# A change to a kernel

A Trainium2 kernel in raw Bass. Each change is traced through the code before it is run; then its result is given, and at the end why.

## The kernel

This version passes the check below. Parts that the changes do not touch are left out, as marked.

~~~python
from contextlib import ExitStack
from itertools import zip_longest
import numpy as np
import concourse.bass as bass
from concourse import mybir
F32 = mybir.dt.float32
BF16 = mybir.dt.bfloat16
U8 = mybir.dt.uint8
ALU = mybir.AluOpType
ACT = mybir.ActivationFunctionType
AX_X = mybir.AxisListType.X
P = 128
BATCH, SEQ, D = 16, 64, 256
TOKENS = BATCH * SEQ
TILES = TOKENS // P
PER_TILE = P // SEQ
CTX = 256
CTX_TILE = PER_TILE * CTX
CHUNKS = D // P
BANK = 512
LN_EPS = 1e-5
NEG = float(np.finfo(np.float32).min)
WMAX = (7552, 8464)
LAYERS = [0, 1, 2, 3, 4, 5, 6, 7, 8, 9, 10, 11]
class Core:
# ... lines 26 to 31 stand in the diff
        self.xnT = self.sb(ctx, "xn_feat", [P, CHUNKS, TOKENS])
        self.ctxT = self.sb(ctx, "ctx_feat", [P, CHUNKS, BATCH * CTX])
        self.ident = self.sb(ctx, "ident", [P, P])
        self.hmask16 = self.sb(ctx, "hmask16", [P, 8])
        self.fold = self.sb(ctx, "fold", [P, SEQ])
# ... lines 37 to 40 left out
        self.weights = [self.sb(ctx, f"weights{i}", [P, WMAX[i]]) for i in range(2)]
        self.banks = ctx.enter_context(nc.psum_tensor("banks", [P, 8, BANK], F32))
    def sb(self, ctx, name, shape, dt=F32):
# ... lines 44 to 50 stand in the diff
        names = sorted(self.used)
        self.used = set()
        with self.nc.Block() as block:
            @block.sync
            def _(sp):
                for name in names:
                    sp.sem_clear(self.sems[name])
def linker(eng, sem, start=0):
    count = [start]
    def link(ins):
        count[0] += 1
        ins.then_inc(sem, 1)
        eng.wait_ge(sem, count[0])
    return link
def normalize(k, src=None, turn=True, scale=None, shift=None):
    src = k.x if src is None else src
    nc = k.nc
    with nc.Block() as block:
        @block.vector
        def _(dve):
            link = linker(dve, k.sem("dve_step"))
# ... lines 72 to 80 left out
            for h in range(2):
# ... lines 82 to 84 left out
                for t in range(4 * h, 4 * h + 4):
                    nc.vector.tensor_scalar(k.xn[:, t, :], src[:, t, :], k.meanvar[:, t, 0:1], k.rstd[:, t:t + 1],
                                            ALU.subtract, ALU.mult).then_inc(k.sem("xn_ready"), 1)
        @block.scalar
        def _(act):
# ... lines 90 to 93 left out
            for h in range(TILES // 4 if turn else 0):
                for c in range(CHUNKS):
                    act.wait_ge(k.sem("xnT_in_psum"), CHUNKS * h + c + 1)
                    out, raw = k.xnT[:, c, h * BANK:(h + 1) * BANK], k.banks[:, CHUNKS * h + c, :]
# ... lines 98 to 112 left out
def project(k, jobs, src=None, chunks=CHUNKS, tokens=TOKENS, then=None):
    nc = k.nc
    src = k.xnT if src is None else src
# ... lines 116 to 138 left out
            def _(dve):
                for n, (j, h) in enumerate(halves):
                    dve.wait_ge(k.sem("product_used"), n + 1)
                    then(jobs[j][2][:, h * BANK:(h + 1) * BANK])
# ... lines 143 to 152 left out
                nc.scalar.activation(e, e, ACT.Exp, scale=-1.0).then_inc(k.sem("exp_ready"), 1)
# ... lines 154 to 157 left out
        def _(pool):
            for n, (x, e, low) in enumerate(parts):
                pool.wait_ge(k.sem("rounded_ready"), n + 1)
                nc.gpsimd.tensor_tensor(low, e, low, ALU.subtract).then_inc(k.sem("low_ready"), 1)
# ... lines 162 to 164 left out
                dve.wait_ge(k.sem("exp_ready"), n + 1)
# ... lines 166 to 174 left out
    def __init__(self, k, ctx, keys, qchunks, kchunks, vfeat, head, pairs, scale, unroll, jobs, copied=False, topk=False, gated=False,
                 split=False):
        self.keys, self.qchunks, self.kchunks, self.head, self.scale = keys, qchunks, kchunks, head, scale
        self.vfeat, self.copied, self.topk, self.unroll, self.split = vfeat, copied, topk, unroll, split
# ... lines 179 to 187 left out
        self.rows = 2 * head
# ... lines 189 to 192 left out
        self.at = [[] for _ in range(n + self.fold_lag + 3)]
# ... lines 194 to 216 left out
        self.q_heads = k.sb(ctx, "q_heads", [P, bufs, qchunks, self.seqs, P // head * SEQ])
        self.kT = k.sb(ctx, "kT", [P, bufs, kchunks, self.seqs * keys]) if kchunks else None
        self.v = k.sb(ctx, "v", [P, bufs, self.seqs * self.kparts, vfeat])
        self.moving = k.sb(ctx, "unit_rows", [P, bufs, CHUNKS, self.seqs * keys])
        self.probs = k.sb(ctx, "probs", [P, 2, 4, keys])
        self.probsT = k.sb(ctx, "probsT", [P, 2, self.kparts, BANK])
        self.own = k.sb(ctx, "own_out", [P, 2, 4 * self.rows])
        self.factor = k.sb(ctx, "own_factor", [P, n, 4, 2])
        self.oT = k.sb(ctx, "oT", [P, min(2, unroll), qchunks, P])
        self.rowmax = k.sb(ctx, "rowmax", [P, n, 4])
        self.rowsum = k.sb(ctx, "rowsum", [P, n, 4])
        self.sum = k.sb(ctx, "branch", [P, D])
        self.keys_of = None
        self.oT_scale = self.oT_bias = None
    def score(self, k, g):
        flat = k.banks[:, 2 * (g % 2):2 * (g % 2) + 2, :].rearrange("p b n -> p (b n)")
        return flat[:, 0:4 * self.keys].rearrange("p (i n) -> p i n", i=4)
# ... lines 234 to 244 left out
    def bank(self, k, kind, j, i, h):
        return k.banks[:, self.bank_of(self.order.index((kind, j, i, h))), :]
    def wait_job(self, k, eng, kind, j, i, h):
        eng.wait_ge(k.sem("job_ready"), self.order.index((kind, j, i, h)) + 1)
# ... lines 249 to 254 left out
        before = [m for m in range(n) if self.bank_of(m) == self.bank_of(n)]
# ... lines 256 to 261 left out
                eng.wait_ge(k.sem("probsT_ready"), turned)
    def wait_turned_banks(self, k, eng, s):
        for bank in (4, 5):
# ... lines 265 to 287 left out
            pe.wait_ge(k.sem("own_ready"), g + 1)
# ... lines 289 to 299 left out
                pe.wait_ge(k.sem("probsT_ready"), g)
# ... lines 301 to 305 left out
            last.then_inc(k.sem("probs_turned"), 1)
# ... lines 307 to 313 left out
            pe.wait_ge(k.sem("q_heads_ready"), (u * a.seqs + ub) * a.qchunks + max(pair[0] for pair in pairs) + 1)
# ... lines 315 to 317 left out
                pe.wait_ge(k.sem("scores_copied" if a.copied else "exp_ready"), s - 1)
# ... lines 319 to 323 left out
            last.then_inc(k.sem("scores_ready"), 1)
# ... lines 325 to 329 left out
                pe.wait_ge(k.sem("values_ready"), (u + 1) * a.nv)
            pe.wait_ge(k.sem("probsT_ready"), g + 1)
# ... lines 332 to 339 left out
            last.then_inc(k.sem("out_ready"), 1)
# ... lines 341 to 353 left out
                act.wait_ge(k.sem("branch_read"), j - 1)
# ... lines 355 to 364 left out
            act.wait_ge(k.sem("probs_turned"), g + 1)
            if g >= 2:
                act.wait_ge(k.sem("out_ready"), g - 1)
            w = len(a.groups[g][4]) * P
            nc.scalar.copy(a.probsT[0:a.krows, g % 2, :, 0:w], a.turned(k)[0:a.krows, :, 0:w]).then_inc(k.sem("probsT_ready"), 1)
        run(a.slot(s, 2))
        if a.topk and s < n:
            act.wait_ge(k.sem("scores_ready"), s + 1)
            if s >= 2:
                act.wait_ge(k.sem("outside_ready"), s - 1)
            nc.scalar.copy(a.masked[:, s % 2, :, :], a.score(k, s)).then_inc(k.sem("scores_copied"), 1)
        g = s - a.exp_lag
        if 0 <= g < n:
            act.wait_ge(k.sem("rowmax_ready"), g + 1)
            if g >= 2:
                act.wait_ge(k.sem("probs_turned"), g - 1)
# ... lines 381 to 384 left out
            last.then_inc(k.sem("exp_ready"), 1)
        run(a.slot(s, 3))
def attend_dve(k, a, dve, link, job, mask=None):
# ... lines 388 to 402 left out
                dve.wait_ge(k.sem("scores_ready"), g + 1)
                if mask is not None:
                    if g >= 2:
                        dve.wait_ge(k.sem("probs_turned"), g - 1)
# ... lines 407 to 410 left out
                                        ALU.mult).then_inc(k.sem("rowmax_ready"), 1)
# ... lines 412 to 422 left out
            dve.wait_ge(k.sem("out_ready"), g + 1)
# ... lines 424 to 428 left out
                                    ALU.mult).then_inc(k.sem("own_ready"), 1)
# ... lines 430 to 438 left out
                                    m[:, :].unsqueeze(2).broadcast_to([P, n, SEQ]), ALU.mult).then_inc(k.sem("q_heads_ready"), 1)
# ... lines 440 to 446 left out
    rows = seqs * CTX // P
# ... lines 448 to 453 left out
        bank = a.bank(k, kind, j, i, h)
# ... lines 455 to 481 left out
                last = nc.tensor.matmul(bank[:, 0:17], a.oT[:, j % 2, c, :], w["wgate"][:, c, :], start=(c == 0), stop=(c == CHUNKS - 1))
# ... lines 483 to 485 left out
                last = nc.tensor.matmul(bank[:, 0:D], a.oT[:, j % 2, c, :], w["wo"][:, c, :], start=(c == 0), stop=(c == a.qchunks - 1))
# ... lines 487 to 493 left out
        rows, out = P, a.v[:, j % 2, i:i + BANK // width, h * BANK:h * BANK + width]
    else:
        width, rows = D, SEQ
        out = a.v[0:SEQ, j % 2, :, :]
    copy(out, a.bank(k, "v", j, i, h)[0:rows, :].rearrange("p (i w) -> p i w", w=width)).then_inc(k.sem("values_ready"), 1)
def act_jobs(k, a, bk, gate=None, values=False):
# ... lines 500 to 504 left out
                act.wait_ge(k.sem("q_heads_ready"), j * PER_TILE * a.qchunks)
# ... lines 506 to 517 left out
def dve_jobs(k, a, link, t, bo=None, factor=None, gate=None, factor_of=None, values=True):
# ... lines 519 to 531 left out
                nc.vector.tensor_tensor(a.sum[:, :], src, bo, ALU.add).then_inc(k.sem("branch_read"), 1)
                dve.wait_ge(k.sem("branch_read"), j + 1)
# ... lines 534 to 539 left out
                last.then_inc(k.sem("branch_read"), 1)
    return job
def pairs16():
    return [[(fc, fc, fc, 32 * j) for j in range(4)] for fc in range(CHUNKS)]
# ... lines 544 to 549 left out
        def _(sp):
            sp.dma_start(mask8[:, :], k.dram[name]).then_inc(k.sem("mask_loaded"), 16)
            sp.wait_ge(k.sem("mask_loaded"), 16)
    k.clear()
def context_attention(k, w, topk):
    nc = k.nc
    unroll = TILES
    with ExitStack() as ctx:
        a = Attention(k, ctx, CTX, CHUNKS, CHUNKS, D, 16, pairs16(), 0.25, unroll, context_jobs(CHUNKS, D), copied=topk, topk=topk)
        a.oT_bias = w["bv"]
        qT = k.xn[:, :, :].rearrange("p t d -> p (t d)").rearrange("p (c n) -> p c n", c=CHUNKS)
# ... lines 561 to 569 left out
        with nc.Fori(0, TILES // unroll) as t:
# ... lines 571 to 591 left out
                        nc.vector.tensor_scalar(a.rowmax[:, g, :], best[:, :, 0], -a.scale, None, ALU.mult).then_inc(k.sem("rowmax_ready"), 1)
# ... lines 593 to 597 left out
                dve.wait_ge(k.sem("exp_ready"), g + 1)
# ... lines 599 to 603 left out
            with nc.Block() as block:
                @block.gpsimd
                def _(pool):
# ... lines 607 to 616 left out
                    for s in range(len(a.groups) + 1):
# ... lines 618 to 627 left out
                            pool.wait_ge(k.sem("scores_copied"), s + 1)
# ... lines 629 to 635 left out
                        if s >= 1:
                            g = s - 1
                            pool.wait_ge(k.sem("topk_step"), 64 * (g + 1))
                            pool.wait_ge(k.sem("exp_ready"), g + 1)
                            nc.gpsimd.tensor_tensor(work[:, g % 2], a.masked[:, g % 2], work[:, g % 2],
                                                    ALU.subtract).then_inc(k.sem("outside_ready"), 1)
                @block.tensor
                def _(pe):
                    attend_pe(k, a, pe, projections(k, a, w, t, lambda j, c: k.ctxT[:, c, ctx_cols(j)]))
                @block.scalar
                def _(act):
                    attend_act(k, a, act, act_jobs(k, a, w["bk"], values=topk))
                @block.vector
                def _(dve):
                    link = linker(dve, k.sem("dve_step"))
                    best_keys.done = 0
                    attend_dve(k, a, dve, link, dve_jobs(k, a, link, t, w["bo"], values=not topk), best_keys if topk else None)
# ... lines 653 to 658 left out
def self_attention(k, w, a, qT, kT, mask=None, gates=None, factor_of=None, factor=None, bo=None):
    nc = k.nc
    unroll = a.unroll
    with nc.Fori(0, TILES // unroll) as t:
# ... lines 663 to 665 left out
        with nc.Block() as block:
            @block.gpsimd
            def _(pool):
                for j in range(unroll):
                    mask_queries(k, a, pool, j, lambda c, b: qT[:, c, bass.ds((t * unroll + j) * P + b * SEQ, SEQ)])
                    copy_rows(k, a, pool, j, k.xnT[:, :, bass.ds((t * unroll + j) * P, P)])
            @block.tensor
            def _(pe):
                attend_pe(k, a, pe, projections(k, a, w, t, None))
            @block.scalar
            def _(act):
                attend_act(k, a, act, act_jobs(k, a, None, gate=gates and gates[0]))
            @block.vector
            def _(dve):
                link = linker(dve, k.sem("dve_step"))
                jobs = dve_jobs(k, a, link, t, bo=bo, factor=factor,
                                gate=gates and (lambda dve, j: gates[1](dve, link, j)),
# ... lines 683 to 724 stand in the diff
        with nc.Block() as block:
            @block.scalar
            def _(act):
                for c in range(CHUNKS):
                    nc.scalar.activation(sq[:, c, :], qT[:, c, :], ACT.Square).then_inc(k.sem("squares_ready"), 1)
                for n, (c, h) in enumerate(parts):
                    act.wait_ge(k.sem("norm_in_psum"), n + 1)
# ... lines 732 to 778 stand in the diff
    unroll = TILES
    normalize(k, src=k.xn, scale=w["gamma"], shift=w["beta"])
    with ExitStack() as ctx:
        a = Attention(k, ctx, CTX, inner // P, inner // P, inner, 64, pairs64(inner // P, False), 0.125, unroll,
# ... lines 783 to 785 left out
        with nc.Block() as block:
            @block.scalar
            def _(act):
                nc.scalar.activation(opening[:, :], w["gate"], ACT.Tanh)
        with nc.Fori(0, TILES // unroll) as t:
            def ctx_cols(u):
                return bass.ds((t * a.units + u) * CTX, CTX)
            with nc.Block() as block:
                @block.gpsimd
                def _(pool):
                    for u in range(a.units):
                        if u:
                            copy_rows(k, a, pool, u, k.ctxT[:, :, ctx_cols(u)])
                        pool.wait_ge(k.sem("queries_ready"), 2 * (u // PER_TILE + 1))
# ... lines 800 to 803 left out
                def _(pe):
                    attend_pe(k, a, pe, projections(k, a, w, t, lambda u, c: k.ctxT[:, c, ctx_cols(u)],
                                                    lambda j, c: k.xnT[:, c, bass.ds((t * unroll + j) * P, P)]))
                @block.scalar
                def _(act):
                    attend_act(k, a, act, act_jobs(k, a, None))
                @block.vector
                def _(dve):
                    link = linker(dve, k.sem("dve_step"))
                    attend_dve(k, a, dve, link, dve_jobs(k, a, link, t, w["bo"], factor=opening[:, 0:1]))
            k.clear()
BUILDERS |= {1: layer1_attn, 2: layer2_ffn, 3: layer3_xattn}
def layout_attention(g, out):
    a = "L0_attn_"
    later = (np.arange(SEQ)[None, :] > (np.arange(P) % SEQ)[:, None]) * np.float32(NEG)
    out[1] = dict(wq=_mat(g[a + "W_q"].T), wk=_mat(g[a + "W_k"].T), wv=_mat(g[a + "W_v"].T), wo=_mat(g[a + "W_o"].T),
                  beta=_col(np.repeat(g[a + "beta_param"], 16)), causal=later.astype(np.float32))
# ... lines 821 to 827 stand in the diff
    a = "L1_xattn_"
    kv = g[a + "w_kv"]
    out[3] = dict(wq=_mat(g[a + "w_q"]), wk=_mat(kv[:, :1024]), wv=_mat(kv[:, 1024:]), wo=_mat(g[a + "w_out"]),
                  gamma=_col(g[a + "ln_gamma"]), beta=_col(g[a + "ln_beta"]), bo=_row(g[a + "b_out"]), gate=_row(g[a + "gate"]))
def rms_inverse(k, ones, src, squares, inv, chunks, scale_rows):
    nc = k.nc
    with nc.Block() as block:
        @block.gpsimd
        def _(pool):
            for n in range(chunks):
                if n >= 2:
                    pool.wait_ge(k.sem("sumsq_ready"), n - 1)
                cols = src[:, :, n * BANK:(n + 1) * BANK]
                nc.gpsimd.tensor_tensor(squares[:, n % 2, :, :], cols, cols, ALU.mult).then_inc(k.sem("squares_ready"), 1)
        @block.scalar
        def _(act):
            for n in range(chunks):
                act.wait_ge(k.sem("sumsq_ready"), n + 1)
                nc.scalar.activation(inv[:, n * BANK:(n + 1) * BANK], k.banks[:, n % 4, :], ACT.Sqrt, bias=scale_rows["eps"],
                                     scale=1.0 / D).then_inc(k.sem("rms_ready"), 1)
        @block.tensor
        def _(pe):
            for n in range(chunks):
                pe.wait_ge(k.sem("squares_ready"), n + 1)
# ... lines 852 to 857 left out
        def _(dve):
            for n in range(chunks):
                cols = slice(n * BANK, (n + 1) * BANK)
                dve.wait_ge(k.sem("rms_ready"), n + 1)
                nc.vector.reciprocal(inv[:, cols], inv[:, cols]).then_inc(k.sem("inverse_ready"), 1)
# ... lines 863 to 867 left out
def rotate(k, straight, swapped, cos, sin, batch, n):
    nc = k.nc
    with nc.Block() as block:
        @block.gpsimd
        def _(pool):
            for c in range(straight.shape[1]):
                v = swapped[:, c, :].rearrange("p (b q) -> p b q", q=n)
                nc.gpsimd.tensor_tensor(v, v, sin.unsqueeze(1).broadcast_to([P, batch, n]), ALU.mult).then_inc(k.sem("sine_ready"), 1)
# ... lines 876 to 885 left out
def layer9_xattn(k, w):
# ... lines 887 to 889 left out
    with ExitStack() as ctx:
        a = Attention(k, ctx, CTX, CHUNKS, 0, P, 64, pairs64(CHUNKS, True), 0.125, unroll, context_jobs(0, P), copied=True)
        qT = k.xn[:, :, :].rearrange("p t d -> p (t d)").rearrange("p (c n) -> p c n", c=CHUNKS)
        kT = k.sb(ctx, "kT_all", [P, 1, keys_all])
# ... lines 894 to 899 left out
            def _(sp):
                sp.dma_start(mask8[:, :], k.dram["mask_last"]).then_inc(k.sem("mask_loaded"), 16)
                sp.wait_ge(k.sem("mask_loaded"), 16)
            @block.vector
            def _(dve):
                nc.vector.memset(eps[:, :], 1e-6)
                nc.vector.tensor_scalar(gain[:, :], w["rms"], 1.0, None, ALU.add)
# ... lines 907 to 929 left out
                                            ALU.add).then_inc(k.sem("scores_copied"), 1)
                    dve.wait_ge(k.sem("scores_copied"), g + 1)
# ... lines 932 to 941 left out
                            pool.wait_ge(k.sem("scores_copied"), a.per_tile * (j - 1))
# ... lines 943 to 947 left out
                def _(pe):
                    attend_pe(k, a, pe, projections(k, a, w, t, None))
                @block.scalar
                def _(act):
                    attend_act(k, a, act, act_jobs(k, a, None))
                @block.vector
                def _(dve):
                    link = linker(dve, k.sem("dve_step"))
                    attend_dve(k, a, dve, link, dve_jobs(k, a, link, t), mask(link))
# ... lines 957 to 965 left out
    xq, xqT, hq, hqT, ident, x_turned, h_turned = buf
# ... lines 967 to 1006 left out
                link = linker(act, k.sem("act_step"))
# ... lines 1008 to 1022 left out
                link = linker(dve, k.sem("dve_step"))
# ... lines 1024 to 1064 left out
            def _(act):
                nc.scalar.copy(ident[:, :], k.ident[:, :])
            @block.tensor
            def _(pe):
                pe.wait_ge(k.sem("abs_ready"), 1)
                nc.tensor.matmul(k.banks[:, 1, 0:2], w["ones"], tot[:, :], start=True, stop=True).then_inc(k.sem("total_ready"), 1)
# ... lines 1071 to 1106 left out
        def finish(dve, link, t, j):
            nc.vector.scalar_tensor_tensor(work[:, 0:D], k.banks[:, 4, 0:D], sc[:, j % 2, 6:7], w["b2"], ALU.mult, ALU.add).then_inc(k.sem("added"), 1)
            dve.wait_ge(k.sem("added"), j + 1)
            link(nc.vector.tensor_tensor(k.x[:, t, :], k.x[:, t, :], work[:, 0:D], ALU.add))
# ... lines 1111 to 1131 left out
            def _(pe):
                pe.wait_ge(k.sem("abs_ready"), 1)
                nc.tensor.matmul(k.banks[:, 1, 0:2], w["ones"], tot[:, :], start=True, stop=True).then_inc(k.sem("total_ready"), 1)
# ... lines 1135 to 1167 left out
        def finish(dve, link, t, j):
            nc.vector.tensor_tensor(k.x[:, t, :], k.x[:, t, :], k.banks[:, 4, 0:D], ALU.add).then_inc(k.sem("added"), 1)
        two_layers(k, F32, TILES, x_act, x_dve, h_act, lambda *_: None, h_dve, finish, w1, w2,
                   (xq, xqT, hq, hqT, k.ident[:, :], k.banks[:, 5, :], k.banks[:, 0:2, :].rearrange("p b n -> p (b n)")))
PROTOS, RANK = 32, 16
# ... lines 1173 to 1348 left out
STATES = 16
# ... lines 1350 to 1362 left out
        def _(dve):
            link = linker(dve, k.sem("dve_step"))
            for t in range(TILES):
                dve.wait_ge(k.sem("tile_ready"), t + 1)
                evacuate(dve, link, t, k.banks[:, t % 2, 0:D])
# ... lines 1368 to 1390 left out
        def _(act):
            for c, (_, out, _, _, tmp) in enumerate(items):
                act.wait_ge(k.sem("taps_done"), n * (ntaps - 1) + c + 1)
                nc.scalar.activation(out, tmp, ACT.Silu)
# ... lines 1395 to 1414 left out
        def _(act):
            nc.scalar.activation(neg_a[:, :, :], a_log, ACT.Exp).then_inc(k.sem("a_ready"), 1)
        @block.gpsimd
        def _(pool):
            nc.gpsimd.memset(decay[:, :, :], 0.0)
# ... lines 1420 to 1525 left out
        def finish(dve, link, t, psum):
            nc.vector.tensor_tensor(k.x[:, t, :], k.x[:, t, :], psum, ALU.add).then_inc(k.sem("tile_used"), 1)
# ... lines 1528 to 1534 left out
            def _(pool):
                nc.gpsimd.tensor_copy(s[:, :, :], k.xn[:, :, :])
# ... lines 1537 to 1557 left out
                def _(dve):
                    nc.vector.tensor_tensor(u[:, :, :], u[:, :, :], z[:, :, :], ALU.mult)
# ... lines 1560 to 1566 left out
            def _(dve):
                link = linker(dve, k.sem("dve_step"))
                for op, row in ((ALU.mult, w["mg"]), (ALU.add, w["mb"])):
                    link(nc.vector.tensor_tensor(k.xn[:, :, :], k.xn[:, :, :], row.unsqueeze(1).broadcast_to([P, TILES, D]), op))
                nc.vector.tensor_tensor(s[:, :, :], s[:, :, :], k.xn[:, :, :], ALU.add)
# ... lines 1572 to 1601 left out
DH = 4
HD = D // DH
# ... lines 1604 to 1611 left out
        def _(pool):
            nc.gpsimd.memset(eps, 1e-6).then_inc(k.sem("eps_ready"), 1)
            for n, (x, s) in enumerate(parts):
                pool.wait_ge(k.sem("inverse_ready"), n + 1)
                nc.gpsimd.tensor_tensor(x, x, s, ALU.mult)
# ... lines 1617 to 1625 left out
        def _(pe):
            for n, (x, s) in enumerate(parts):
                pe.wait_ge(k.sem("squares_ready"), n + 1)
                nc.tensor.matmul(k.banks[:, n, :], same64, s, start=True, stop=True).then_inc(k.sem("sums_in_psum"), 1)
        @block.vector
        def _(dve):
            for n, (x, s) in enumerate(parts):
                dve.wait_ge(k.sem("norm_ready"), n + 1)
                nc.vector.reciprocal(s, s).then_inc(k.sem("inverse_ready"), 1)
# ... lines 1635 to 1655 left out
                def _(pool):
                    nc.gpsimd.tensor_tensor(kb[:, :, :], kk[:, :, :], vb[:, :, :], ALU.mult).then_inc(k.sem("kb_ready"), 1)
                    pool.wait_ge(k.sem("kb_ready"), 1)
                    nc.gpsimd.tensor_tensor(vb[:, :, :], v[:, :, :], vb[:, :, :], ALU.mult)
# ... lines 1660 to 1707 left out
                def _(act):
                    for n in range(4):
                        act.wait_ge(k.sem("mix_ready"), n + 1)
                        nc.scalar.copy(mixed[:, n // 2, (n % 2) * BANK:(n % 2 + 1) * BANK], k.banks[:, n, :])
# ... lines 1712 to 1723 left out
def delta_tiles(k, ctx, w, sources):
# ... lines 1725 to 1748 left out
    def heads(bank, width):
        return B[:, bank, 0:DH * width].rearrange("p (h n) -> p h n", h=DH)
# ... lines 1751 to 1759 left out
    with nc.Fori(0, TILES // unroll) as t:
        def cols(j):
            return bass.ds((t * unroll + j) * P, P)
        with nc.Block() as block:
# ... lines 1764 to 1956 left out
            def _(dve):
# ... lines 1958 to 1991 left out
                def mix(j):
# ... lines 1993 to 2028 left out
                    dst = k.x[:, t * unroll + j, :]
# ... lines 2030 to 2034 left out
def layout_delta(g, out):
# ... lines 2036 to 2048 left out
    for h in range(DH):
        for r0 in range(0, 192, 64):
            row = 192 * h + r0
# ... lines 2052 to 2061 left out
def build(nc, dram, places, layers):
    with ExitStack() as ctx:
        k = Core(nc, ctx, dram)
        loaded = ctx.enter_context(nc.semaphore("weights_loaded"))
        first = ctx.enter_context(nc.semaphore("first_loads"))
        rest = ctx.enter_context(nc.semaphore("rest_loads"))
        stored = ctx.enter_context(nc.semaphore("out_stored"))
        with nc.Block() as block:
            @block.sync
            def _(sp):
                sp.dma_start(k.x[:, :, :], dram["x"].rearrange("(t c) s d -> (c s) t d", c=PER_TILE)).then_inc(first, 16)
                sp.dma_start(k.ident[:, :], dram["ident"]).then_inc(first, 16)
                for name, table in (("hmask16", k.hmask16), ("hmask64", k.hmask64), ("fold", k.fold)):
                    sp.dma_start(table[:, :], dram[name]).then_inc(rest, 16)
                n = dram[f"w{layers[0]}"].shape[1]
                sp.dma_start(k.weights[layers[0] % 2][:, 0:n], dram[f"w{layers[0]}"]).then_inc(loaded, 16)
                sp.dma_start(k.ctxT[:, :, :], dram["ctxT"].rearrange("(c p) n -> p c n", p=P)).then_inc(rest, 16)
# ... lines 2079 to 2084 stand in the diff
                def _(sp):
                    sp.wait_ge(loaded, 16 * (i + 1))
                    if i == 0:
# ... lines 2088 to 2092 left out
            for name, (at, shape) in places[layer].items():
                size = int(np.prod(shape[1:]))
                v = k.weights[layer % 2][0:shape[0], at:at + size]
                if len(shape) == 3:
# ... lines 2097 to 2102 stand in the diff
                sp.dma_start(dram["out"].rearrange("(t c) s d -> (c s) t d", c=PER_TILE), k.x[:, :, :]).then_inc(stored, 16)
                sp.wait_ge(stored, 16)
def _mat(w):
    w = np.asarray(w)
    return np.ascontiguousarray(w.reshape(-1, P, w.shape[1]).transpose(1, 0, 2)) if w.shape[0] >= P else w[:, None, :]
def _col(v):
    return np.ascontiguousarray(np.asarray(v).reshape(-1, P).T)
def _row(v):
    v = np.asarray(v).reshape(1, -1)
    return np.broadcast_to(v, (P, v.shape[1]))
def layout(inp):
# ... lines 2114 to 2116 left out
    out[0] = dict(wq=_mat(g[a + "wq_w"].T), wk=_mat(g[a + "wk_w"].T), wv=_mat(g[a + "wv_w"].T), wo=_mat(g[a + "wo_w"].T),
                  bq=_col(g[a + "wq_b"]), bk=_col(g[a + "wk_b"]), bv=_col(g[a + "wv_b"]), bo=_row(g[a + "wo_b"]))
    a = "L2_xattn_"
    out[6] = dict(wq=_mat(g[a + "Wq"]), wk=_mat(g[a + "Wk"]), wv=_mat(g[a + "Wv"]), wo=_mat(g[a + "Wo"]),
                  bq=_col(g[a + "bq"]), bk=_col(g[a + "bk"]), bv=_col(g[a + "bv"]), bo=_row(g[a + "bo"]))
# ... lines 2122 to 2128 left out
def kernel(**inputs):
# ... lines 2130 to 2142 left out
    for layer, pieces in layout(inputs).items():
        if layer not in LAYERS:
            continue
        at, place, flat = 0, {}, []
        for name, piece in pieces.items():
            rows = piece.shape[0]
# ... lines 2149 to 2164 left out
~~~

## The check

Each version is built for the chip and then run in the instruction-level simulator with its race detector on. The run must end, and the outputs must be finite and agree with the reference within bounds. A version can fail by a data race, a semaphore race, a deadlock, NaN or inf, wrong values, a read of memory that it has not written, or a refusal by the build. The simulator fills memory that was never written with NaN and refuses most reads of bytes that still belong to an earlier tile. The race detector takes semaphore waits and drains, with what follows from them, as order. Queue order serves between TensorE's matmuls and transposes, except in the row-tile case below; on another engine it does not order a compute instruction's write after an earlier compute instruction's read, whatever the distance. It also counts as data races, when nothing orders them, two engines on one PSUM bank and 32-partition quadrant, reads included; two matmuls from different row tiles of one tiling mode into one bank and quadrant; and two Pool instructions in which different Q7 cores both read or both write the same 16 partitions, the cores being counted from each operand's start partition. A wait on an engine's compute instruction covers its earlier compute instructions. Most reads of SBUF or PSUM bytes last written under another tensor's name are refused, padding included.

## Change 1, to the kernel above

~~~diff
--- before.py
+++ after.py
@@ -26,6 +26,7 @@
     def __init__(self, nc, ctx, dram):
         self.nc, self.ctx, self.dram = nc, ctx, dram
         self.sems, self.used = {}, set()
+        self.layer = None
         self.prefix = ""
         self.x = self.sb(ctx, "x_tok", [P, TILES, D])
         self.xn = self.sb(ctx, "xn_tok", [P, TILES, D])
@@ -44,7 +45,7 @@
         return ctx.enter_context(self.nc.sbuf_tensor(f"{self.prefix}{name}", shape, dt))
     def sem(self, name):
         if name not in self.sems:
-            self.sems[name] = self.ctx.enter_context(self.nc.semaphore(name))
+            self.sems[name] = self.layer.enter_context(self.nc.semaphore(name))
         self.used.add(name)
         return self.sems[name]
     def clear(self):
@@ -683,42 +684,225 @@
                                 factor_of=factor_of and (lambda dve, j: factor_of(dve, link, j)))
                 attend_dve(k, a, dve, link, jobs, mask and mask(link))
         k.clear()
+class Short:
+    def __init__(self, k, ctx, w, qT, kT, causal):
+        self.w, self.qT, self.kT = w, qT, kT
+        self.scores_used = "causal_added" if causal else "shifted"
+        self.own = k.sb(ctx, "own_heads", [P, 4])
+        self.q_heads = k.sb(ctx, "q_heads", [P, 2, CHUNKS, PER_TILE, 4 * SEQ])
+        self.v = k.sb(ctx, "v_pad", [P, 2, 2, D])
+        self.ones = k.sb(ctx, "ones_pad", [P, 2, 32])
+        self.raw = k.sb(ctx, "raw_scores", [P, 2, 16, SEQ])
+        self.probs = k.sb(ctx, "probs", [P, 2, 16, SEQ])
+        self.probsT = k.sb(ctx, "probsT", [P, 2, 8, P])
+        self.rowmax = k.sb(ctx, "rowmax", [P, TILES, 16])
+        self.rinv = k.sb(ctx, "row_inverse", [P, PER_TILE, P])
+        self.oT = k.sb(ctx, "oT", [P, TILES, CHUNKS, P])
+def short_pool(k, a, pool, causal):
+    nc = k.nc
+    nc.gpsimd.tensor_tensor(a.own[:, :], k.hmask16[:, 0:4], k.hmask16[:, 4:8], ALU.add).then_inc(k.sem("own_ready"), 1)
+    nc.gpsimd.memset(a.ones[:, :, :], 0.0).then_inc(k.sem("pads_ready"), 1)
+    nc.gpsimd.memset(a.v[:, :, :, :], 0.0).then_inc(k.sem("pads_ready"), 1)
+    pool.wait_ge(k.sem("pads_ready"), 2)
+    for ab in range(2):
+        nc.gpsimd.memset(a.ones[:, ab, 16 * ab:16 * ab + 16], 1.0).then_inc(k.sem("pads_ready"), 1)
+    pool.wait_ge(k.sem("own_ready"), 1)
+    def heads(j):
+        if j >= 2:
+            pool.wait_ge(k.sem("scores_ready"), j - 1)
+        for fc in range(CHUNKS):
+            for sb in range(PER_TILE):
+                last = nc.gpsimd.tensor_tensor(a.q_heads[:, j % 2, fc, sb, :].rearrange("p (h q) -> p h q", q=SEQ),
+                                               a.qT[:, fc, j * P + sb * SEQ:j * P + (sb + 1) * SEQ].unsqueeze(1).broadcast_to([P, 4, SEQ]),
+                                               a.own[:, :].unsqueeze(2).broadcast_to([P, 4, SEQ]), ALU.mult)
+        last.then_inc(k.sem("q_heads_ready"), 1)
+    heads(0)
+    for j in range(TILES):
+        if j + 1 < TILES:
+            heads(j + 1)
+        if causal:
+            pool.wait_ge(k.sem("rowmax_ready"), j + 1)
+            if j >= 2:
+                pool.wait_ge(k.sem("exp_ready"), j - 1)
+            raw = a.raw[:, j % 2, :, :]
+            nc.gpsimd.tensor_tensor(a.probs[:, j % 2, :, :], raw, a.rowmax[:, j, :].unsqueeze(2).broadcast_to([P, 16, SEQ]),
+                                    ALU.subtract).then_inc(k.sem("shifted"), 1)
+def short_pe(k, a, pe, branch=None):
+    nc, w = k.nc, a.w
+    def values(j):
+        if j >= 1:
+            pe.wait_ge(k.sem("values_ready"), j)
+        for c in range(CHUNKS):
+            last = nc.tensor.matmul(k.banks[:, 2, 0:D], k.xnT[:, c, j * P:(j + 1) * P], w["wv"][:, c, :], start=(c == 0), stop=(c == CHUNKS - 1))
+        last.then_inc(k.sem("values_in_psum"), 1)
+    for s in range(TILES + 4):
+        j = s
+        if j < TILES:
+            pe.wait_ge(k.sem("q_heads_ready"), j + 1)
+            if j >= 1:
+                pe.wait_ge(k.sem(a.scores_used), j)
+            for fc in range(CHUNKS):
+                for sb in range(PER_TILE):
+                    for m in range(2):
+                        for r in range(2):
+                            rows = slice(64 * r, 64 * r + 64)
+                            at = ((fc * 2 + m) * PER_TILE + sb) * SEQ
+                            last = nc.tensor.matmul(k.banks[:, r, at:at + SEQ], a.q_heads[rows, j % 2, fc, sb, m * P:(m + 1) * P],
+                                                    a.kT[rows, fc, j * P + sb * SEQ:j * P + (sb + 1) * SEQ], start=True, stop=True)
+            last.then_inc(k.sem("scores_ready"), 1)
+            values(j)
+        if branch:
+            branch(s)
+        j = s - 1
+        if 0 <= j < TILES:
+            pe.wait_ge(k.sem("exp_ready"), j + 1)
+            if j >= 1:
+                pe.wait_ge(k.sem("probsT_ready"), j)
+            for i in range(8):
+                last = nc.tensor.transpose(k.banks[:, 4 + i // 4, (i % 4) * P:(i % 4 + 1) * P],
+                                           a.probs[:, j % 2, 2 * i:2 * i + 2, :].rearrange("p b n -> p (b n)"), k.ident[:, :])
+            last.then_inc(k.sem("probs_turned"), 1)
+        j = s - 2
+        if 0 <= j < TILES:
+            pe.wait_ge(k.sem("probsT_ready"), j + 1)
+            pe.wait_ge(k.sem("values_ready"), j + 1)
+            if j >= 1:
+                pe.wait_ge(k.sem("normed"), j)
+            for sums in range(2):
+                for fc in range(CHUNKS):
+                    for ab in range(2):
+                        for turn in range(2):
+                            for q in range(4):
+                                sb, r, m = (q + turn) % 2, q // 2, q % 2
+                                rows = slice(64 * sb, 64 * sb + 64)
+                                f = fc * P + 32 * q
+                                own = a.ones[rows, ab, :] if sums else a.v[rows, j % 2, ab, f:f + 32]
+                                at = (sums * CHUNKS + fc) * SEQ
+                                last = nc.tensor.matmul(k.banks[32 * q:32 * q + 32, 6 + sb, at:at + SEQ], own,
+                                                        a.probsT[rows, j % 2, r * 4 + fc * 2 + m, ab * SEQ:(ab + 1) * SEQ],
+                                                        start=(ab == 0), stop=(ab == 1))
+            last.then_inc(k.sem("out_ready"), 1)
+def short_act(k, a, act, values=None):
+    nc = k.nc
+    for s in range(TILES + 1):
+        j = s
+        if j < TILES:
+            act.wait_ge(k.sem("shifted"), j + 1)
+            if j >= 2:
+                act.wait_ge(k.sem("probs_turned"), j - 1)
+            nc.scalar.activation(a.probs[:, j % 2, :, :], a.probs[:, j % 2, :, :], ACT.Exp, scale=0.25).then_inc(k.sem("exp_ready"), 1)
+            if values:
+                values(j)
+        j = s - 1
+        if 0 <= j < TILES:
+            act.wait_ge(k.sem("probs_turned"), j + 1)
+            if j >= 2:
+                act.wait_ge(k.sem("out_ready"), j - 1)
+            nc.scalar.copy(a.probsT[:, j % 2, :, :], k.banks[:, 4:6, :].rearrange("p b (i n) -> p (b i) n", n=P)).then_inc(k.sem("probsT_ready"), 1)
+def padded_values(k, a, j):
+    src = k.banks[:, 2, 0:D].rearrange("p (h e d) -> p h e d", e=2, d=16)
+    dst = a.v[:, j % 2, :, :].rearrange("p s (h e d) -> p s h e d", e=2, d=16)
+    return src, dst
+def short_dve(k, a, dve, link, causal, values=None, finish=None):
+    nc = k.nc
+    for s in range(TILES + 4):
+        j = s
+        if j < TILES:
+            dve.wait_ge(k.sem("scores_ready"), j + 1)
+            score = k.banks[:, 0:2, :].rearrange("p r (i n) -> p (r i) n", n=SEQ)
+            if causal is not None:
+                if j >= 2:
+                    dve.wait_ge(k.sem("shifted"), j - 1)
+                raw = a.raw[:, j % 2, :, :]
+                nc.vector.tensor_tensor(raw, score, causal.unsqueeze(1).broadcast_to([P, 16, SEQ]), ALU.add).then_inc(k.sem(a.scores_used), 1)
+                dve.wait_ge(k.sem(a.scores_used), j + 1)
+                nc.vector.reduce_max(a.rowmax[:, j, :], raw, AX_X).then_inc(k.sem("rowmax_ready"), 1)
+            else:
+                link(nc.vector.reduce_max(a.rowmax[:, j, :], score, AX_X))
+                if j >= 2:
+                    dve.wait_ge(k.sem("probs_turned"), j - 1)
+                nc.vector.tensor_tensor(a.probs[:, j % 2, :, :], score, a.rowmax[:, j, :].unsqueeze(2).broadcast_to([P, 16, SEQ]),
+                                        ALU.subtract).then_inc(k.sem("shifted"), 1)
+            if values:
+                values(j)
+        if finish:
+            finish(s)
+        j = s - 2
+        if 0 <= j < TILES:
+            dve.wait_ge(k.sem("out_ready"), j + 1)
+            link(nc.vector.reciprocal(a.rinv[:, :, :], k.banks[:, 6:8, P:2 * P]))
+            nc.vector.tensor_tensor(a.oT[:, j, :, :].rearrange("p c (b q) -> p b c q", q=SEQ),
+                                    k.banks[:, 6:8, 0:P].rearrange("p b (c q) -> p b c q", q=SEQ),
+                                    a.rinv[:, :, :].rearrange("p b (c q) -> p b c q", q=SEQ), ALU.mult).then_inc(k.sem("normed"), 1)
 def layer1_attn(k, w):
     nc = k.nc
     with ExitStack() as ctx:
-        a = Attention(k, ctx, SEQ, CHUNKS, 0, D, 16, pairs16(), 0.25, 4, [("v", 0, 0)], copied=True)
         qT = k.sb(ctx, "qT", [P, CHUNKS, TOKENS])
         kT = k.sb(ctx, "kT_all", [P, CHUNKS, TOKENS])
-        a.oT_scale = share = k.sb(ctx, "dot_share", [P, CHUNKS])
+        share = k.sb(ctx, "dot_share", [P, CHUNKS])
+        a = Short(k, ctx, w, qT, kT, True)
         project(k, [(w[n], c * P, o[:, c, :], None, ACT.Identity) for n, o in (("wq", qT), ("wk", kT)) for c in range(CHUNKS)])
         with nc.Block() as block:
+            @block.gpsimd
+            def _(pool):
+                short_pool(k, a, pool, True)
+            @block.tensor
+            def _(pe):
+                def branch(s):
+                    j = s - 3
+                    if 0 <= j < TILES:
+                        pe.wait_ge(k.sem("normed"), j + 1)
+                        if j:
+                            pe.wait_ge(k.sem("branch_read"), j)
+                        else:
+                            pe.wait_ge(k.sem("wo_shared"), 1)
+                        for c in range(CHUNKS):
+                            last = nc.tensor.matmul(k.banks[:, 3, 0:D], a.oT[:, j, c, :], w["wo"][:, c, :], start=(c == 0), stop=(c == CHUNKS - 1))
+                        last.then_inc(k.sem("branch_in_psum"), 1)
+                short_pe(k, a, pe, branch)
             @block.scalar
             def _(act):
-                nc.scalar.activation(share[:, :], w["beta"], ACT.Sigmoid, scale=-1.0)
+                link = linker(act, k.sem("act_step"))
+                def values(j):
+                    act.wait_ge(k.sem("values_in_psum"), j + 1)
+                    if j >= 2:
+                        act.wait_ge(k.sem("out_ready"), j - 1)
+                    else:
+                        act.wait_ge(k.sem("pads_ready"), 4)
+                    src, dst = padded_values(k, a, j)
+                    for ab in range(2):
+                        last = nc.scalar.copy(dst[:, ab, :, ab, :], src[:, :, ab, :])
+                    last.then_inc(k.sem("values_ready"), 1)
+                link(nc.scalar.activation(share[:, :], w["beta"], ACT.Sigmoid, scale=-1.0))
+                for c in range(CHUNKS):
+                    last = nc.scalar.activation(w["wo"][:, c, :], w["wo"][:, c, :], ACT.Copy, scale=share[:, c:c + 1])
+                last.then_inc(k.sem("wo_shared"), 1)
+                short_act(k, a, act, values)
+            @block.vector
+            def _(dve):
+                link = linker(dve, k.sem("dve_step"))
+                def finish(s):
+                    j = s - 3
+                    if 0 <= j < TILES:
+                        dve.wait_ge(k.sem("branch_in_psum"), j + 1)
+                        nc.vector.tensor_tensor(k.x[:, j, :], k.banks[:, 3, 0:D], k.x[:, j, :], ALU.add).then_inc(k.sem("branch_read"), 1)
+                short_dve(k, a, dve, link, w["causal"], finish=finish)
         k.clear()
-        def mask(link):
-            def causal(dve, g, j, b, n):
-                pr = a.probs[:, g % 2, 0:n, :]
-                nc.vector.tensor_tensor(pr, a.score(k, g)[:, 0:n, :], w["causal"].unsqueeze(1).broadcast_to([P, n, SEQ]),
-                                        ALU.add).then_inc(k.sem("scores_copied"), 1)
-                dve.wait_ge(k.sem("scores_copied"), g + 1)
-                link(nc.vector.reduce_max(a.rowmax[:, g, 0:n], pr, AX_X))
-            return causal
-        self_attention(k, w, a, qT, kT, mask)
 def layer2_ffn(k, w):
     nc = k.nc
     with ExitStack() as ctx:
-        a = Attention(k, ctx, SEQ, CHUNKS, 0, D, 16, pairs16(), 0.25, 4, [("v", 0, 0)], gated=True)
         qT = k.sb(ctx, "qT", [P, CHUNKS, TOKENS])
         kT = k.sb(ctx, "kT_all", [P, CHUNKS, TOKENS])
         sq = k.sb(ctx, "q_squares", [P, CHUNKS, TOKENS])
-        a.oT_bias = w["bv"]
+        a = Short(k, ctx, w, qT, kT, False)
         heat = k.sb(ctx, "heat", [P, 2, CHUNKS])
         softplus(k, [(w["temp"], heat[:, 0, :], heat[:, 1, :])])
-        gate = k.sb(ctx, "gates", [P, 17])
-        best = k.sb(ctx, "gates_best", [P, 8])
-        cols = k.sb(ctx, "gate_cols", [P, 10])
-        factor = k.sb(ctx, "gate_factor", [P, 1])
+        gate = k.sb(ctx, "gates", [P, TILES, 17])
+        best = k.sb(ctx, "gates_best", [P, TILES, 8])
+        top = k.sb(ctx, "gates_top", [P, TILES, 2])
+        total = k.sb(ctx, "gates_total", [P, TILES, 2])
+        mixed = k.sb(ctx, "gates_mixed", [P, TILES, 4])
+        factor = k.sb(ctx, "gate_factor", [P, TILES])
         project(k, [(w[n], c * P, o[:, c, :], w[bn][:, c:c + 1], ACT.Identity)
                     for n, bn, o in (("wq", "bq", qT), ("wk", "bk", kT)) for c in range(CHUNKS)])
         parts = [(c, h) for c in range(CHUNKS) for h in range(TOKENS // BANK)]
@@ -732,47 +916,95 @@
                     nc.scalar.activation(sq[:, c, h * BANK:(h + 1) * BANK], k.banks[:, n, :], ACT.Sqrt).then_inc(k.sem("norm_ready"), 1)
             @block.tensor
             def _(pe):
-                pe.wait_ge(k.sem("squares_ready"), CHUNKS)
                 for n, (c, h) in enumerate(parts):
+                    pe.wait_ge(k.sem("squares_ready"), c + 1)
                     nc.tensor.matmul(k.banks[:, n, :], w["same16"], sq[:, c, h * BANK:(h + 1) * BANK],
                                      start=True, stop=True).then_inc(k.sem("norm_in_psum"), 1)
             @block.vector
             def _(dve):
                 link = linker(dve, k.sem("dve_step"))
-                dve.wait_ge(k.sem("norm_ready"), len(parts))
-                link(nc.vector.reciprocal(sq[:, :, :], sq[:, :, :]))
-                link(nc.vector.tensor_tensor(qT[:, :, :], qT[:, :, :], sq[:, :, :], ALU.mult))
-                for c in range(CHUNKS):
-                    nc.vector.tensor_scalar(qT[:, c, :], qT[:, c, :], w["qe"][:, c:c + 1], w["temp"][:, c:c + 1], ALU.add, ALU.mult)
+                for n, (c, h) in enumerate(parts):
+                    at = slice(h * BANK, (h + 1) * BANK)
+                    dve.wait_ge(k.sem("norm_ready"), n + 1)
+                    link(nc.vector.reciprocal(sq[:, c, at], sq[:, c, at]))
+                    link(nc.vector.tensor_tensor(qT[:, c, at], qT[:, c, at], sq[:, c, at], ALU.mult))
+                    nc.vector.tensor_scalar(qT[:, c, at], qT[:, c, at], w["qe"][:, c:c + 1], w["temp"][:, c:c + 1], ALU.add, ALU.mult)
         k.clear()
-        def gate_act(act, j):
-            act.wait_ge(k.sem("gate_max_ready"), j + 1)
-            nc.scalar.activation(gate[:, 0:15], gate[:, 0:15], ACT.Exp, bias=cols[:, 0:1], accum_out=cols[:, 2:3])
-            nc.scalar.activation(gate[:, 15:17], gate[:, 15:17], ACT.Exp, bias=cols[:, 1:2],
-                                 accum_out=cols[:, 3:4]).then_inc(k.sem("gate_exp_ready"), 1)
-        def gate_dve(dve, link, j):
-            a.wait_job(k, dve, "g", j, 0, 0)
-            nc.vector.tensor_tensor(gate[:, :], a.bank(k, "g", j, 0, 0)[:, 0:17], w["bgate"], ALU.add).then_inc(k.sem("gates_read"), 1)
-            dve.wait_ge(k.sem("gates_read"), j + 1)
-            nc.vector.reduce_max(cols[:, 0:1], gate[:, 0:15], AX_X)
-            link(nc.vector.reduce_max(cols[:, 1:2], gate[:, 15:17], AX_X))
-            nc.vector.tensor_scalar(cols[:, 0:2], cols[:, 0:2], -1.0, None, ALU.mult).then_inc(k.sem("gate_max_ready"), 1)
-        def gate_factor(dve, link, j):
-            dve.wait_ge(k.sem("gate_exp_ready"), j + 1)
-            link(nc.vector.reciprocal(cols[:, 2:4], cols[:, 2:4]))
-            link(nc.vector.max(best[:, :], gate[:, 0:15]))
-            link(nc.vector.reduce_sum(cols[:, 4:5], best[:, 0:3], AX_X))
-            link(nc.vector.tensor_tensor(cols[:, 4:5], cols[:, 4:5], cols[:, 2:3], ALU.mult))
-            link(nc.vector.tensor_scalar(cols[:, 5:7], gate[:, 15:17], cols[:, 3:4], None, ALU.mult))
-            link(nc.vector.reduce_sum(cols[:, 7:8], cols[:, 5:7], AX_X))
-            link(nc.vector.scalar_tensor_tensor(cols[:, 7:8], cols[:, 7:8], 2.0, cols[:, 5:6], ALU.mult, ALU.mult))
-            link(nc.vector.scalar_tensor_tensor(cols[:, 8:9], cols[:, 4:5], 6.0, cols[:, 6:7], ALU.mult, ALU.mult))
-            link(nc.vector.tensor_tensor(factor[:, :], cols[:, 7:8], cols[:, 8:9], ALU.add))
-        self_attention(k, w, a, qT, kT, gates=(gate_act, gate_dve), factor_of=gate_factor, factor=factor[:, 0:1])
+        def branch_bank(j):
+            return k.banks[:, (0, 1, 2, 4)[j // 2], j % 2 * D:(j % 2 + 1) * D]
         with nc.Block() as block:
+            @block.gpsimd
+            def _(pool):
+                short_pool(k, a, pool, False)
+                nc.gpsimd.tensor_tensor(k.x[:, :, :], k.x[:, :, :], w["bo"].unsqueeze(1).broadcast_to([P, TILES, D]),
+                                        ALU.add).then_inc(k.sem("bias_added"), 1)
+            @block.tensor
+            def _(pe):
+                def gates(s):
+                    j = s - 3
+                    if 0 <= j < TILES:
+                        pe.wait_ge(k.sem("normed"), j + 1)
+                        for c in range(CHUNKS):
+                            last = nc.tensor.matmul(k.banks[:, 3, 17 * j:17 * (j + 1)], a.oT[:, j, c, :], w["wgate"][:, c, :],
+                                                    start=(c == 0), stop=(c == CHUNKS - 1))
+                        last.then_inc(k.sem("gate_in_psum"), 1)
+                short_pe(k, a, pe, gates)
+                pe.wait_ge(k.sem(a.scores_used), TILES)
+                for j in range(TILES):
+                    for c in range(CHUNKS):
+                        last = nc.tensor.matmul(branch_bank(j), a.oT[:, j, c, :], w["wo"][:, c, :], start=(c == 0), stop=(c == CHUNKS - 1))
+                    last.then_inc(k.sem("branch_in_psum"), 1)
+            @block.scalar
+            def _(act):
+                short_act(k, a, act)
+                act.wait_ge(k.sem("gates_shifted"), 2)
+                nc.scalar.activation(gate[:, :, :], gate[:, :, :], ACT.Exp).then_inc(k.sem("gate_exp_ready"), 1)
             @block.vector
             def _(dve):
-                nc.vector.tensor_tensor(k.x[:, :, :], k.x[:, :, :], w["bo"].unsqueeze(1).broadcast_to([P, TILES, D]), ALU.add)
+                link = linker(dve, k.sem("dve_step"))
+                def values(j):
+                    dve.wait_ge(k.sem("values_in_psum"), j + 1)
+                    if j >= 2:
+                        dve.wait_ge(k.sem("out_ready"), j - 1)
+                    else:
+                        dve.wait_ge(k.sem("pads_ready"), 4)
+                    src, dst = padded_values(k, a, j)
+                    row = w["bv"].rearrange("p (h e d) -> p h e d", e=2, d=16)
+                    for ab in range(2):
+                        last = nc.vector.tensor_tensor(dst[:, ab, :, ab, :], src[:, :, ab, :], row[:, :, ab, :], ALU.add)
+                    last.then_inc(k.sem("values_ready"), 1)
+                def wide(col, n):
+                    return col.unsqueeze(2).broadcast_to([P, TILES, n])
+                short_dve(k, a, dve, link, None, values)
+                dve.wait_ge(k.sem("gate_in_psum"), TILES)
+                logits = k.banks[:, 3, 0:17 * TILES].rearrange("p (t n) -> p t n", n=17)
+                link(nc.vector.tensor_tensor(gate[:, :, :], logits, w["bgate"].unsqueeze(1).broadcast_to([P, TILES, 17]), ALU.add))
+                spans = (slice(0, 15), slice(15, 17))
+                for i, at in enumerate(spans):
+                    last = nc.vector.reduce_max(top[:, :, i], gate[:, :, at], AX_X)
+                link(last)
+                for i, at in enumerate(spans):
+                    nc.vector.tensor_tensor(gate[:, :, at], gate[:, :, at], wide(top[:, :, i], at.stop - at.start),
+                                            ALU.subtract).then_inc(k.sem("gates_shifted"), 1)
+                dve.wait_ge(k.sem("gate_exp_ready"), 1)
+                for j in range(TILES):
+                    nc.vector.max(best[:, j, :], gate[:, j, 0:15])
+                for i, at in enumerate(spans):
+                    last = nc.vector.reduce_sum(total[:, :, i], gate[:, :, at], AX_X)
+                link(last)
+                nc.vector.reciprocal(total[:, :, :], total[:, :, :])
+                link(nc.vector.reduce_sum(mixed[:, :, 0], best[:, :, 0:3], AX_X))
+                link(nc.vector.tensor_tensor(mixed[:, :, 0], mixed[:, :, 0], total[:, :, 0], ALU.mult))
+                link(nc.vector.tensor_tensor(mixed[:, :, 1:3], gate[:, :, 15:17], wide(total[:, :, 1], 2), ALU.mult))
+                link(nc.vector.reduce_sum(mixed[:, :, 3], mixed[:, :, 1:3], AX_X))
+                link(nc.vector.scalar_tensor_tensor(mixed[:, :, 3], mixed[:, :, 3], 2.0, mixed[:, :, 1], ALU.mult, ALU.mult))
+                link(nc.vector.scalar_tensor_tensor(mixed[:, :, 0], mixed[:, :, 0], 6.0, mixed[:, :, 2], ALU.mult, ALU.mult))
+                link(nc.vector.tensor_tensor(factor[:, :], mixed[:, :, 3], mixed[:, :, 0], ALU.add))
+                dve.wait_ge(k.sem("bias_added"), 1)
+                for j in range(TILES):
+                    dve.wait_ge(k.sem("branch_in_psum"), j // 2 * 2 + 2)
+                    nc.vector.scalar_tensor_tensor(k.x[:, j, :], branch_bank(j), factor[:, j:j + 1], k.x[:, j, :], ALU.mult, ALU.add)
+        k.clear()
 def layer3_xattn(k, w):
     nc = k.nc
     inner = 1024
@@ -821,7 +1053,7 @@
     a = "L0_ffn_"
     same = (np.arange(P)[:, None] // 16 == np.arange(P)[None, :] // 16).astype(np.float32)
     out[2] = dict(wq=_mat(g[a + "Wq"].T), wk=_mat(g[a + "Wk"].T), wv=_mat(g[a + "Wv"].T), wo=_mat(g[a + "Wp"].T),
-                  bq=_col(g[a + "bq"]), bk=_col(g[a + "bk"]), bv=_col(g[a + "bv"]), bo=_row(g[a + "bp"]),
+                  bq=_col(g[a + "bq"]), bk=_col(g[a + "bk"]), bv=_row(g[a + "bv"]), bo=_row(g[a + "bp"]),
                   temp=_col(np.repeat(g[a + "temperature"].reshape(-1), 16)), qe=_col(g[a + "query_embedding"].reshape(-1)),
                   wgate=_mat(np.concatenate([g[a + "Wr"], g[a + "Ws"]]).T),
                   bgate=_row(np.concatenate([g[a + "br"], g[a + "bs"]])), same16=same)
@@ -2079,6 +2311,7 @@
                 sp.wait_ge(first, 2 * 16)
         for i, layer in enumerate(layers):
             k.prefix = f"sub{layer}_"
+            k.sems, k.layer = {}, ExitStack()
             normalize(k)
             with nc.Block() as block:
                 @block.sync
@@ -2097,6 +2330,9 @@
                     v = v.rearrange("p (a b) -> p a b", a=shape[1])
                 w[name] = v
             BUILDERS[layer](k, w)
+            if k.used:
+                k.clear()
+            k.layer.close()
         with nc.Block() as block:
             @block.sync
             def _(sp):
~~~

### Trace

1. Hunks in order.
- Core: `self.layer`; `sem` enters semaphores in the layer's stack.
- `Short` and its `short_*` functions: q_heads, v, raw, probs, probsT with two slots; rinv with one; oT and rowmax per tile. Banks 0-1 scores, 2 values, 4-5 transposes, 6-7 output and row sums.
- `layer1_attn`: one block; branch in bank 3; `wo` scaled in place.
- `layer2_ffn`: norm block per part; gates in bank 3; branches in banks 0, 1, 2, 4; bias on Pool.
- Layout: `bv` becomes a row.
- `build`: fresh `sems` per layer, clear, close.

2. Semaphore lifetime. Could a reused semaphore start above zero? Every `sem` call adds the name to `used`, `if k.used: k.clear()` clears what is left, and only then `k.layer.close()` runs. `k.layer` is set before `normalize(k)`, the first printed user. Within layer 2, the norm block's `k.clear()` separates its `dve_step` from the next linker's. Whether `project` clears is left out; its one printed name, `product_used`, does not occur in the new block.

3. Score layout. For (fc, m, sb, r) the stationary operand is 64 rows by 128 columns and the output is `banks[:, r, at:at+64]`, at = ((fc*2+m)*2+sb)*64, largest 448, so it ends at 512. Do two row tiles meet in a bank? Row tile r writes only bank r. Slot r*8+fc*4+m*2+sb pairs up so that transpose i = r*4+fc*2+m puts sb*64+key on partitions and ab*64+query on columns. `own` sums two 4-column masks and so picks the head within the 64-row half.

4. Output. `sb, r, m = (q + turn) % 2, q // 2, q % 2`: feature quarter q of chunk fc holds heads 2q and 2q+1, hence r = q//2, m = q%2, matching `r * 4 + fc * 2 + m`. Row tile sb writes bank 6+sb only. For one (sums, fc), bank and quadrant receive ab=0 with start, then ab=1 without it. No other start falls in that bank and quadrant between them; the next group's start clears bits but not data, as the Trainium skill's PSUM page states. Columns run to 256, with sums at 128:256, which `reciprocal` reads.

5. Probs reuse in layer 1. Pool writes `probs[j%2]` after `exp_ready >= j-1` only, while PE transposes of tile j-2 read it. Is that unordered? Take j=2: Pool waits `rowmax_ready >= 3`, whose add waited `scores_ready >= 3`. PE issues scores 2 at s=2, after tile 0's transposes at s=1, and a wait on that matmul covers earlier PE instructions. So the missing `probs_turned` wait is implied. Layer 2 waits for it explicitly on DVE.

6. Other slots. raw[j%2] is rewritten after `shifted >= j-1`; that Pool subtract waited for rowmax, so the earlier reduce is covered too. q_heads waits `scores_ready >= j-1`. v waits `out_ready >= j-1`, or `pads_ready >= 4` for the first two tiles. probsT waits `out_ready >= j-1`. rinv has one slot: DVE's tile j reciprocal could overtake tile j-1's multiply, since queue order does not protect it. But it waits `out_ready >= j+1`, and PE's output j waited `normed >= j`, which closes the cycle.

7. Pads. Two memsets, a wait for 2, two more memsets, then 4 seen by the value writer. PE reads `ones` only after `values_ready`, so the pads reach it transitively. No increment past 2 can precede Pool's own wait.

8. Deadlock, layer 1. At s=0, heads(0), scores 0, causal add, shift, Exp, values; no cycle. At s=4: PE scores 4 need causal_added 4 (DVE s=3); values 4 need values_ready 4 (ACT s=3); branch 1 needs normed 2 (DVE s=3) and branch_read 1 (DVE s=3); transposes 3 need exp_ready 4 (ACT s=3) and probsT_ready 3; output 2 needs probsT_ready 3 and normed 2. ACT values 4 need out_ready 3 from this PE trip, which needs nothing from ACT's s=4. DVE finishes branch 1, then norms tile 2 from the same PE trip. The tail reaches output 7 at s=9 and branch 7 at s=10, inside 12 trips.

9. Deadlock, layer 2. DVE at s=4 issues shifted 5 before it waits for values_in_psum 5 and out_ready 3. PE's s=4 work needs values_ready 4 and normed 2 from DVE's earlier trip, and exp_ready 4, which follows shifted 4. No loop of waits.

10. Norm block. PE now starts on `squares_ready >= c+1`. DVE overwrites qT part n after `norm_ready >= n+1`; ACT's Sqrt follows both Squares on that engine, so their reads are covered. ACT overwrites sq after `norm_in_psum`. The reciprocal and multiply are linked.

11. Layer 2 tail. Branch bank reuse: banks 0-1 wait shifted 8; bank 2 is free because output 7 waited values_ready 8; bank 4 because it waited probsT_ready 8. DVE reads a branch bank only after both its halves: thresholds 2, 2, 4, 4 through 8. Gate columns 17*j end at 136 and are read after `gate_in_psum` 8. `bias_added` orders Pool's update of x before DVE's.

12. Gate arithmetic. `link(last)` covers the earlier reductions and maxima; the unlinked reciprocal is covered by the following linked reduce_sum. The formula keeps the factors 2 and 6. Adding bv to values equals adding it after normalization, since the weights sum to one.

13. Legality and bytes. Each DVE instruction has at most one PSUM tensor; Pool touches none. The normalizing multiply has three free dimensions. Layer 2's weights are about 2750 columns against 7552. `ACT.Copy` with a [P,1] scale fits scale as an ACTIVATE pointer operand; the Trainium skill does not say whether the builder restricts it for Copy. Short needs about 46 KiB beside qT, kT and sq at 24 KiB and roughly 120 KiB of fixed tensors, within about 208 KiB.

14. Weighing: no fault survives. The riskiest access is Pool's overwrite of probs, closed by `dve.wait_ge(k.sem("scores_ready"), j + 1)` through rowmax_ready. Remaining doubt lies in builder rules for the Copy scale and reused semaphore names. The forecast is that it passes.

Verdict before the run: it passes the check (chance of passing: 82 in 100).

### Result

The version passed the check. It also gave the right result on a Trainium2 chip.

## Why change 1 passed

A near version failed with a data race:

~~~text
PsumBankConflict: PSUM bank conflict (core 0): Activation READ(banks) and the earlier DVE READ(banks) both use PSUM bank 6, partitions 0-31, and nothing orders them: the earlier instruction is DVE instruction #2416 and engine Activation is only synchronized with DVE instructions through #2414.
Prior Instruction I-8206 : DVE TensorTensor wait:S[dve_step]>=1 out=[dt.float32@sub1_oT_set:[[2048, 128], [64, 2], [128, 2], [1, 64]]] in=[dt.float32@banks_set+3072:[[4096, 128], [512, 2], [1, 128]], dt.float32@sub1_row_inverse_set:[[256, 128], [1, 256]]] op=AluOpType.mult  update:S[normed]++1
[cut]
~~~

From that version to this one (the hunks that bear on the fault; 9 others are left out):

~~~diff
--- before.py
+++ after.py
@@ -733,5 +734,5 @@
             pe.wait_ge(k.sem("values_ready"), j)
         for c in range(CHUNKS):
-            last = nc.tensor.matmul(k.banks[:, 6, D:2 * D], k.xnT[:, c, j * P:(j + 1) * P], w["wv"][:, c, :], start=(c == 0), stop=(c == CHUNKS - 1))
+            last = nc.tensor.matmul(k.banks[:, 2, 0:D], k.xnT[:, c, j * P:(j + 1) * P], w["wv"][:, c, :], start=(c == 0), stop=(c == CHUNKS - 1))
         last.then_inc(k.sem("values_in_psum"), 1)
     for s in range(TILES + 4):
@@ -739,6 +740,6 @@
         if j < TILES:
             pe.wait_ge(k.sem("q_heads_ready"), j + 1)
-            if j >= 2:
-                pe.wait_ge(k.sem("scores_used"), j - 1)
+            if j >= 1:
+                pe.wait_ge(k.sem(a.scores_used), j)
             for fc in range(CHUNKS):
                 for sb in range(PER_TILE):
@@ -747,5 +748,5 @@
                             rows = slice(64 * r, 64 * r + 64)
                             at = ((fc * 2 + m) * PER_TILE + sb) * SEQ
-                            last = nc.tensor.matmul(k.banks[:, 2 * (j % 2) + r, at:at + SEQ], a.q_heads[rows, j % 2, fc, sb, m * P:(m + 1) * P],
+                            last = nc.tensor.matmul(k.banks[:, r, at:at + SEQ], a.q_heads[rows, j % 2, fc, sb, m * P:(m + 1) * P],
                                                     a.kT[rows, fc, j * P + sb * SEQ:j * P + (sb + 1) * SEQ], start=True, stop=True)
             last.then_inc(k.sem("scores_ready"), 1)
@@ -800,5 +801,5 @@
             nc.scalar.copy(a.probsT[:, j % 2, :, :], k.banks[:, 4:6, :].rearrange("p b (i n) -> p (b i) n", n=P)).then_inc(k.sem("probsT_ready"), 1)
 def padded_values(k, a, j):
-    src = k.banks[:, 6, D:2 * D].rearrange("p (h e d) -> p h e d", e=2, d=16)
+    src = k.banks[:, 2, 0:D].rearrange("p (h e d) -> p h e d", e=2, d=16)
     dst = a.v[:, j % 2, :, :].rearrange("p s (h e d) -> p s h e d", e=2, d=16)
     return src, dst
@@ -809,11 +810,11 @@
         if j < TILES:
             dve.wait_ge(k.sem("scores_ready"), j + 1)
-            score = k.banks[:, 2 * (j % 2):2 * (j % 2) + 2, :].rearrange("p r (i n) -> p (r i) n", n=SEQ)
+            score = k.banks[:, 0:2, :].rearrange("p r (i n) -> p (r i) n", n=SEQ)
             if causal is not None:
                 if j >= 2:
                     dve.wait_ge(k.sem("shifted"), j - 1)
                 raw = a.raw[:, j % 2, :, :]
-                nc.vector.tensor_tensor(raw, score, causal.unsqueeze(1).broadcast_to([P, 16, SEQ]), ALU.add).then_inc(k.sem("scores_used"), 1)
-                dve.wait_ge(k.sem("scores_used"), j + 1)
+                nc.vector.tensor_tensor(raw, score, causal.unsqueeze(1).broadcast_to([P, 16, SEQ]), ALU.add).then_inc(k.sem(a.scores_used), 1)
+                dve.wait_ge(k.sem(a.scores_used), j + 1)
                 nc.vector.reduce_max(a.rowmax[:, j, :], raw, AX_X).then_inc(k.sem("rowmax_ready"), 1)
             else:
~~~

The easiest place to break was the values bank. Layer 1's ACT `values(j)` reads PSUM while DVE normalizes an older tile from banks 6 and 7. For tile 2, ACT waits `out_ready` 1, and DVE's tile 0 reciprocal and multiply wait the same `out_ready` 1. No line orders that ACT read against tile 0's `normed`.

The near version put values in `k.banks[:, 6, D:2 * D]`. Its message names the DVE multiply into `sub1_oT`, reading `banks` from 3072 = 6 × 512, after `dve_step` 1; that is tile 0. The Activation instruction is not printed. It is likely the tile 2 copy through `padded_values`, the only printed ACT read in that block outside banks 4 and 5. The columns are disjoint and both accesses are reads. The check's rule, and the Trainium skill's PSUM page, still count two engines on one bank and quadrant.

Here `src = k.banks[:, 2, 0:D]` moves that read away. Bank 2 is free because scores now use only `k.banks[:, r, at:at + SEQ]`, guarded by `pe.wait_ge(k.sem(a.scores_used), j)`. Bank 2 passes between PE and ACT by `values_in_psum` and `values_ready`. Banks 6 and 7 belong to PE and DVE, ordered by `out_ready` and `normed`.

The trace in hindsight. The forecast was right. Recounts agree: score columns end at 512, output columns at 256, gate columns at 136; `Short` takes 46,864 bytes, and layer 2's weights 2,747 columns.

The pass reasons are sound, but the decisive question, which engines share each bank in layer 1's loop, was never asked. Step 1 lists values in bank 2 and outputs in 6-7; steps 4 and 8 give row tiles and waits; only step 11 reasons bank by bank, for layer 2's tail. Step 14 chose the `probs` overwrite as riskiest, while the near failure was a bank shared by ACT and DVE.

The result settles the doubts over the `ACT.Copy` scale and reused semaphore names. Step 3's mask meaning, step 2's remark on `project` and step 13's fixed total rest partly on left-out lines.

To carry over. When a change packs several results into free columns of a PSUM bank, list the engines that touch each bank and quadrant, reads included, and find the wait that orders each pair; disjoint columns do not help.
